# A change to a kernel

A Trainium2 kernel in Tile for eight cores. Each change is traced through the code before it is run; then its result is given, and at the end why.

## The inputs

From the reference program:

~~~python
kernel_name = 'mk_seq_postln_d2_jaxref_r8_543aa2'
~~~

The reference program's inputs, by name, type and shape, before any split over the cores:

~~~text
L0_attn_x: bfloat16 [4, 1024, 128]
L0_attn_Wq: bfloat16 [128, 128]
L0_attn_bq: bfloat16 [128]
L0_attn_Wk: bfloat16 [128, 128]
L0_attn_bk: bfloat16 [128]
L0_attn_Wv: bfloat16 [128, 128]
L0_attn_bv: bfloat16 [128]
L0_attn_Wo: bfloat16 [128, 128]
L0_attn_bo: bfloat16 [128]
L0_ffn_gate_w: bfloat16 [8, 128]
L0_ffn_w1: bfloat16 [8, 128, 448]
L0_ffn_w2: bfloat16 [8, 448, 128]
L0_ffn_w3: bfloat16 [8, 128, 448]
L1_ffn_U1: bfloat16 [128, 32]
L1_ffn_V1: bfloat16 [32, 512]
L1_ffn_b1: bfloat16 [512]
L1_ffn_U2: bfloat16 [512, 32]
L1_ffn_V2: bfloat16 [32, 128]
L1_ffn_b2: bfloat16 [128]
~~~

## The kernel

This version passes the check below.

~~~python
import numpy as np
import concourse.bass as bass
from concourse import mybir
BF = mybir.dt.bfloat16
F32 = mybir.dt.float32
ACT = mybir.ActivationFunctionType
ALU = mybir.AluOpType
AX = mybir.AxisListType
B, S, D = 4, 1024, 128
E, F = 8, 448
CAP = 320
NC = 8
EPS = 1e-5
ISQ = float(1.0 / np.sqrt(128.0))
def input_shard_spec():
    return {}
def kernel(tc, ins, outs):
    nc = tc.nc
    out = outs[0]
    x = ins["L0_attn_x"]
    import ml_dtypes
    cbf = np.zeros((128, 384), dtype=np.float32)
    cbf[:, 0:128] = np.eye(128)
    cbf[:, 128:256] = np.triu(np.ones((128, 128)))
    cbf[:, 256:384] = 1.0
    cbf_dram = nc.inline_tensor(cbf.astype(ml_dtypes.bfloat16), name="consts_bf")
    before = np.zeros((NC, NC), dtype=np.float32)
    for r in range(NC):
        before[r, :r] = 1.0
    before_dram = nc.inline_tensor(before, name="cores_before")
    with tc.manual_schedule(), tc.sbuf_pool(name="cst", bufs=1) as cst, tc.sbuf_pool(
        name="wk", bufs=2
    ) as wk, tc.sbuf_pool(name="moe", bufs=3) as moe, tc.psum_pool(name="ps", bufs=1) as ps:
        def bank(shape, dtype, k, name):
            return ps.tile(shape, dtype, name=name, tag=name, offset=2048 * k)
        pid = nc.sync.partition_id()
        xn = cst.tile([128, B, 8, 128], BF, name="xn")
        xq = cst.tile([128, B, 128], BF, name="xq")
        consts = cst.tile([128, 384], BF, name="consts")
        ident, triu, ones = consts[:, 0:128], consts[:, 128:256], consts[:, 256:384]
        before_sb = cst.tile([128, NC], F32, name="before_sb")
        wq = cst.tile([128, 128], BF, name="wq")
        wkk = cst.tile([128, 128], BF, name="wkk")
        wv = cst.tile([128, 128], BF, name="wv")
        wo = cst.tile([128, 128], BF, name="wo")
        gw = cst.tile([8, 128], BF, name="gw")
        bq = cst.tile([128, 1], BF, name="bq")
        bk = cst.tile([128, 1], BF, name="bk")
        bv = cst.tile([128, 1], BF, name="bv")
        bo = cst.tile([1, 128], BF, name="bo")
        w1 = cst.tile([128, E, F], BF, name="w1")
        w3 = cst.tile([128, E, F], BF, name="w3")
        w2 = cst.tile([128, 28, 128], BF, name="w2")
        w2m = cst.tile([128, E, 128], BF, name="w2m")
        u1 = cst.tile([128, 32], BF, name="u1")
        v1 = cst.tile([32, 512], BF, name="v1")
        u2 = cst.tile([128, 4, 32], BF, name="u2")
        v2 = cst.tile([32, 128], BF, name="v2")
        b1 = cst.tile([128, 4], BF, name="b1")
        b2 = cst.tile([1, 128], BF, name="b2")
        def load_x(eng, b):
            eng.dma_start(out=xn[:, b], in_=x[b].rearrange("(p t) d -> p t d", t=8))
        nc.scalar.dma_start(out=consts[:], in_=cbf_dram[:, :])
        load_x(nc.scalar, 0)
        nc.scalar.dma_start(out=wkk[:], in_=ins["L0_attn_Wk"][:, :])
        nc.scalar.preload_act_table_set("natural_log_exp_and_others")
        nc.sync.dma_start(
            out=xq[:], in_=x[:, bass.ds(pid * 128, 128), :].rearrange("b p d -> p b d")
        )
        nc.sync.dma_start(out=wq[:], in_=ins["L0_attn_Wq"][:, :])
        with nc.allow_non_contiguous_dma("small bias columns"):
            nc.gpsimd.dma_start(out=bk[:], in_=ins["L0_attn_bk"][:].rearrange("(p o) -> p o", o=1))
            nc.gpsimd.dma_start(out=bq[:], in_=ins["L0_attn_bq"][:].rearrange("(p o) -> p o", o=1))
        load_x(nc.sync, 1)
        nc.sync.dma_start(out=wo[:], in_=ins["L0_attn_Wo"][:, :])
        nc.sync.dma_start(out=wv[:], in_=ins["L0_attn_Wv"][:, :])
        load_x(nc.sync, 2)
        load_x(nc.sync, 3)
        posi = cst.tile([128, 8, 128], mybir.dt.int32, name="posi")
        nc.gpsimd.iota(posi[:], pattern=[[1, 8], [8, 128]], base=-S // 2, channel_multiplier=0)
        posv = posi[:].rearrange("p t n -> p (t n)")
        with nc.allow_non_contiguous_dma("small bias columns"):
            nc.gpsimd.dma_start(out=bv[:], in_=ins["L0_attn_bv"][:].rearrange("(p o) -> p o", o=1))
        nc.gpsimd.dma_start(out=bo[:], in_=ins["L0_attn_bo"][:].rearrange("(o d) -> o d", o=1))
        nc.gpsimd.dma_start(out=gw[:], in_=ins["L0_ffn_gate_w"][:, :])
        w1d, w3d = ins["L0_ffn_w1"], ins["L0_ffn_w3"]
        w2f = ins["L0_ffn_w2"][:, :, :].rearrange("e f m -> (e f) m")
        nc.gpsimd.memset(w2m[:], 0.0)
        for h in range(4):
            es = slice(2 * h, 2 * h + 2)
            nc.sync.dma_start(out=w1[:, es], in_=w1d[es].rearrange("e m f -> m e f"))
            nc.sync.dma_start(out=w3[:, es], in_=w3d[es].rearrange("e m f -> m e f"))
            nc.sync.dma_start(
                out=w2[:, 7 * h : 7 * h + 7],
                in_=w2f[896 * h : 896 * (h + 1)].rearrange("(t p) m -> p t m", p=128),
            )
            if h == 0:
                w2d = ins["L0_ffn_w2"][:, :, :].rearrange("(h two) f m -> two f h m", two=2)
                w2mv = w2m[:].rearrange("p (h two) m -> p h two m", two=2)
                nc.sync.dma_start(out=w2mv[0:64, :, 0], in_=w2d[0, 384:448])
                nc.sync.dma_start(out=w2mv[64:128, :, 1], in_=w2d[1, 0:64])
        nc.sync.dma_start(
            out=before_sb[:], in_=before_dram[bass.ds(pid, 1), :].broadcast_to([128, NC])
        )
        nc.sync.dma_start(out=u1[:], in_=ins["L1_ffn_U1"][:, :])
        nc.sync.dma_start(out=v1[:], in_=ins["L1_ffn_V1"][:, :])
        nc.sync.dma_start(out=u2[:], in_=ins["L1_ffn_U2"][:, :].rearrange("(t p) r -> p t r", p=128))
        nc.sync.dma_start(out=v2[:], in_=ins["L1_ffn_V2"][:, :])
        with nc.allow_non_contiguous_dma("small bias columns"):
            nc.sync.dma_start(out=b1[:], in_=ins["L1_ffn_b1"][:].rearrange("(t p) -> p t", p=128))
        nc.sync.dma_start(out=b2[:], in_=ins["L1_ffn_b2"][:].rearrange("(o d) -> o d", o=1))
        warm = cst.tile([128, 512], BF, name="warm")
        nc.vector.memset(warm[:], 0.0)
        eps_t = cst.tile([128, 1], F32, name="eps_t")
        nc.vector.memset(eps_t[:], EPS)
        onesf = cst.tile([33, 512], BF, name="onesf")
        nc.vector.memset(onesf[:], 1.0)
        crow = cst.tile([33, 512], BF, name="crow")
        nc.vector.memset(crow[:], 0.0)
        pos2 = cst.tile([128, S], F32, name="pos2")
        maskb = cst.tile([128, S], F32, name="maskb")
        x1 = cst.tile([128, B, 128], F32, name="x1")
        x1T = cst.tile([128, B, 128], BF, name="x1T")
        x1Tf = cst.tile([128, B, 128], F32, name="x1Tf")
        W12 = cst.tile([128, 512], BF, name="W12")
        W34 = cst.tile([128, 4, 128], BF, name="W34")
        def rstd_of(dst, var, n):
            t = wk.tile([128, n], F32, name="lnv")
            nc.scalar.activation(t[:], var, ACT.Ln, bias=eps_t[:, 0:1])
            nc.scalar.activation(dst, t[:], ACT.Exp, scale=-0.5)
        def dummy(n, k=7):
            d = bank([128, 512], F32, k, "dmy")
            for i in range(n):
                nc.tensor.matmul(d[:], warm[:, 0:128], warm[:], start=True, stop=True)
        T = {}
        def xtrans(b):
            T["xtp", b] = xtp = bank([128, S], BF, 4, f"xtp{b}")
            for t in range(8):
                nc.tensor.transpose(xtp[:, t * 128 : (t + 1) * 128], xn[:, b, t], ident)
        def xcopy(b):
            T["xT", b] = xT = wk.tile([128, S], BF, name="xT", bufs=3)
            nc.vector.tensor_copy(xT[:], T["xtp", b][:])
        def scores(b, h):
            if h == 0:
                T["sp", b] = bank([128, S], F32, 2 * (b % 2), f"sp{b}")
            sp, bs, hs = T["sp", b], slice(b * 128, (b + 1) * 128), slice(h * 512, (h + 1) * 512)
            nc.tensor.matmul(sp[:, hs], crow[:, bs], onesf[:], start=True, stop=False)
            nc.tensor.matmul(sp[:, hs], QT[:, bs], T["xT", b][:, hs], start=False, stop=True)
        def ttr(b):
            T["sm", b] = sm = wk.tile([128, S], F32, name="sm_sb")
            mx = wk.tile([128, 1], F32, name="mx")
            nc.vector.tensor_tensor_reduce(
                sm[:], T["sp", b][:], maskb[:], ISQ, -3.0e38, ALU.mult, ALU.max, accum_out=mx[:]
            )
            T["nmx", b] = nmx = wk.tile([128, 1], F32, name="nmx")
            nc.vector.tensor_scalar(nmx[:], mx[:], -1.0, None, ALU.mult)
        def expo(b):
            T["pr", b] = pr = wk.tile([128, S], BF, name="pr")
            T["sum", b] = ssum = wk.tile([128, 1], F32, name="ssum")
            nc.scalar.activation(pr[:], T["sm", b][:], ACT.Exp, bias=T["nmx", b][:, 0:1], accum_out=ssum[:])
        def ptrans(b):
            T["ptp", b] = ptp = bank([128, S], BF, 5, f"ptp{b}")
            for t in range(8):
                ts = slice(t * 128, (t + 1) * 128)
                nc.tensor.transpose(ptp[:, ts], T["pr", b][:, ts], ident)
        def pcopy(b):
            T["pT", b] = pT = wk.tile([128, S], BF, name="pT")
            if b == 3:
                nc.scalar.copy(pT[:, 0:384], T["ptp", b][:, 0:384])
                nc.vector.tensor_copy(pT[:, 384:1024], T["ptp", b][:, 384:1024])
            else:
                nc.scalar.copy(pT[:], T["ptp", b][:])
        def o1mm(b):
            T["op", b] = op = bank([128, 128], F32, 6, f"op{b}")
            for t in range(8):
                nc.tensor.matmul(
                    op[:], xn[:, b, t], T["pT", b][:, t * 128 : (t + 1) * 128], start=(t == 0), stop=(t == 7)
                )
        def o1copy(b):
            T["o1", b] = o1 = wk.tile([128, 128], BF, name="o1")
            nc.scalar.copy(o1[:], T["op", b][:])
        def ymm(b):
            T["yp", b] = yp = bank([128, 128], F32, 6, f"yp{b}")
            nc.tensor.matmul(yp[:], T["o1", b][:], WT[:], start=True, stop=True)
        def ystat(b):
            rs = wk.tile([128, 1], F32, name="rs")
            nc.vector.reciprocal(rs[:], T["sum", b][:])
            T["y", b] = y = wk.tile([128, 128], F32, name="y")
            nc.vector.scalar_tensor_tensor(y[:], T["yp", b][:], rs[:, 0:1], xb[:, b], ALU.mult, ALU.add)
            st = wk.tile([128, 6], F32, name="st")
            nc.vector.bn_stats(st[:], y[:])
            T["mv", b] = mv = wk.tile([128, 2], F32, name="mv")
            nc.vector.bn_aggr(mv[:], st[:])
        def yrstd(b):
            T["rstd", b] = rstd = wk.tile([128, 1], F32, name="rstd")
            rstd_of(rstd[:], T["mv", b][:, 1:2], 1)
        def apply(b):
            nc.vector.tensor_scalar(
                x1[:, b], T["y", b][:], T["mv", b][:, 0:1], T["rstd", b][:, 0:1], ALU.subtract, ALU.mult
            )
        def x1trans(b):
            T["xt1", b] = xt1 = bank([128, 128], F32, 7, f"xt1{b}")
            nc.tensor.transpose(xt1[:], x1[:, b], identf[:])
        def x1copy(b):
            nc.vector.tensor_copy(x1T[:, b], T["xt1", b][:])
        def x1copyf(b):
            nc.scalar.copy(x1Tf[:, b], T["xt1", b][:])
        dummy(8)
        xtrans(0)
        xcopy(0)
        tpq = bank([128, 512], BF, 5, "tpq")
        for b in range(B):
            nc.tensor.transpose(tpq[:, b * 128 : (b + 1) * 128], xq[:, b], ident)
        xqT = cst.tile([128, 512], BF, name="xqT")
        nc.vector.tensor_copy(xqT[:], tpq[:])
        fp = bank([128, 260], F32, 6, "fp")
        nc.tensor.matmul(fp[:, 0:128], wq[:], wkk[:], start=True, stop=True)
        nc.tensor.matmul(fp[:, 128:129], wkk[:], bq[:], start=True, stop=True)
        nc.tensor.matmul(fp[:, 129:130], wq[:], bk[:], start=True, stop=True)
        nc.tensor.matmul(fp[0:1, 130:131], bk[:], bq[:], start=True, stop=True)
        Aq = cst.tile([128, 128], BF, name="Aq")
        nc.vector.tensor_copy(Aq[:], fp[:, 0:128])
        rcol = cst.tile([128, 1], BF, name="rcol")
        nc.vector.tensor_copy(rcol[:], fp[:, 129:130])
        fcol = cst.tile([128, 1], F32, name="fcol")
        nc.scalar.copy(fcol[:], fp[:, 128:129])
        fbb = cst.tile([1, 1], F32, name="fbb")
        nc.scalar.copy(fbb[:], fp[0:1, 130:131])
        cp = bank([1, 512], F32, 1, "cp")
        nc.tensor.matmul(cp[:], rcol[:], xqT[:], start=True, stop=True)
        qp = bank([128, 512], F32, 0, "qp")
        nc.tensor.matmul(qp[:], Aq[:], xqT[:], start=True, stop=True)
        QT = cst.tile([128, 512], BF, name="QT")
        nc.vector.tensor_scalar(crow[0:1, :], cp[:], fbb[:, 0:1], None, ALU.add)
        cf = cst.tile([1, 512], F32, name="cf")
        nc.scalar.activation(cf[:], cp[:], ACT.Identity, bias=fbb[:, 0:1])
        nc.scalar.activation(QT[:], qp[:], ACT.Identity, bias=fcol[:, 0:1])
        nc.gpsimd.tensor_tensor(crow[32:33, :], cf[:], crow[0:1, :], ALU.subtract)
        nc.vector.scalar_tensor_tensor(pos2[:], posv, -0.5 / (S / 4) ** 2, posv, ALU.mult, ALU.mult)
        nc.scalar.activation(maskb[:], pos2[:], ACT.Exp)
        xtrans(1)
        xcopy(1)
        scores(0, 0)
        scores(0, 1)
        xtrans(2)
        ttr(0)
        xcopy(2)
        scores(1, 0)
        scores(1, 1)
        tpo = bank([128, 136], BF, 7, "tpo")
        nc.tensor.transpose(tpo[:, 0:128], wo[:], ident)
        nc.tensor.transpose(tpo[:, 128:136], gw[:], consts[0:8, 0:8])
        woT = cst.tile([128, 128], BF, name="woT")
        nc.scalar.copy(woT[:], tpo[:, 0:128])
        gT = cst.tile([128, 8], F32, name="gT")
        nc.scalar.copy(gT[:], tpo[:, 128:136])
        expo(0)
        wp = bank([128, 2, 128], F32, 6, "wp")
        nc.tensor.matmul(wp[:, 0], wv[:], woT[:], start=True, stop=True)
        nc.tensor.matmul(wp[:, 1], bv[:, 0:1].broadcast_to([128, 128]), woT[:], start=True, stop=False)
        nc.tensor.matmul(wp[:, 1], onesf[0:1, 0:128], bo[:], start=False, stop=True)
        WT = cst.tile([128, 128], BF, name="WT")
        nc.vector.tensor_copy(WT[:], wp[:, 0])
        bias_s = cst.tile([128, 1, 128], F32, name="bias_s")
        nc.vector.tensor_copy(bias_s[:, 0], wp[:, 1])
        identf = cst.tile([128, 128], F32, name="identf")
        nc.gpsimd.tensor_copy(identf[:], ident)
        xb = cst.tile([128, B, 128], F32, name="xb")
        nc.gpsimd.tensor_tensor(xb[:], xq[:], bias_s[:].broadcast_to([128, B, 128]), ALU.add)
        ttr(1)
        ptrans(0)
        scores(2, 0)
        xtrans(3)
        pcopy(0)
        expo(1)
        o1mm(0)
        scores(2, 1)
        xcopy(3)
        o1copy(0)
        ymm(0)
        ttr(2)
        ptrans(1)
        scores(3, 0)
        pcopy(1)
        ystat(0)
        expo(2)
        yrstd(0)
        o1mm(1)
        scores(3, 1)
        apply(0)
        o1copy(1)
        ymm(1)
        x1trans(0)
        ttr(3)
        ptrans(2)
        pcopy(2)
        x1copy(0)
        ystat(1)
        expo(3)
        yrstd(1)
        o1mm(2)
        apply(1)
        o1copy(2)
        x1copyf(0)
        ymm(2)
        x1trans(1)
        ystat(2)
        ptrans(3)
        x1copy(1)
        pcopy(3)
        yrstd(2)
        apply(2)
        x1copyf(1)
        o1mm(3)
        x1trans(2)
        x1copy(2)
        o1copy(3)
        ymm(3)
        x1copyf(2)
        ystat(3)
        yrstd(3)
        apply(3)
        x1trans(3)
        x1copy(3)
        x1copyf(3)
        selv = None
        R = {}
        def route_logits():
            R["lg"] = lg = bank([128, B, E], F32, 6, "lg")
            for b in range(B):
                nc.tensor.matmul(lg[:, b], x1Tf[:, b], gT[:], start=True, stop=True)
        sel = cst.tile([128, B, E], BF, name="sel")
        selv = sel[:].rearrange("p b e -> p (b e)")
        pe = cst.tile([128, B, E], F32, name="pe")
        tot = cst.tile([128, 32], BF, name="tot")
        cnt = cst.tile([128, 32], F32, name="cnt")
        wgt = cst.tile([128, B, E], F32, name="wgt")
        every = cst.tile([128, NC, 32], BF, name="every")
        tmpc = cst.tile([128, NC, 32], F32, name="tmpc")
        wfin = cst.tile([128, B, E], F32, name="wfin")
        def route_top2():
            lgs = cst.tile([128, B, E], F32, name="lgs")
            nc.vector.tensor_copy(lgs[:], R["lg"][:])
            srt = cst.tile([128, B, E], F32, name="srt")
            for b in range(B):
                nc.vector.max(srt[:, b], lgs[:, b])
            nc.vector.tensor_tensor(sel[:], lgs[:], srt[:, :, 1:2].broadcast_to([128, B, E]), ALU.is_ge)
            nc.vector.tensor_tensor(pe[:], lgs[:], srt[:, :, 0:1].broadcast_to([128, B, E]), ALU.subtract)
        def route_exp():
            nc.scalar.activation(pe[:], pe[:], ACT.Exp)
            nc.scalar.preload_act_table_set("silu_and_others")
        def route_counts():
            R["cps"] = cps = bank([128, 2, 32], F32, 7, "cps")
            nc.tensor.matmul(cps[:, 0], ones, selv, start=True, stop=True)
            nc.tensor.matmul(cps[:, 1], triu, selv, start=True, stop=True)
        def route_tot():
            nc.vector.tensor_copy(tot[:], R["cps"][:, 0])
            nc.vector.tensor_copy(cnt[:], R["cps"][:, 1])
        def route_gather():
            with tc.collective(replica_groups=[list(range(NC))], shared_outs=[every[:]], sems=1) as cc:
                (recv,) = cc.sems
                cc.remote_dma_broadcast_einops(every[:], tot[:], remote_sem=recv, repeat="R p f -> S p R f")
                cc.wait_inc(recv, 16, acquire=[every[:]])
            nc.gpsimd.tensor_tensor(
                tmpc[:], every[:], before_sb[:].rearrange("p (r o) -> p r o", o=1).broadcast_to([128, NC, 32]),
                ALU.mult,
            )
        def route_probs():
            gs = cst.tile([128, B], F32, name="gs")
            nc.vector.tensor_reduce(gs[:], pe[:], AX.X, ALU.add)
            gr = cst.tile([128, B, 1], F32, name="gr")
            nc.vector.reciprocal(gr[:, :, 0], gs[:])
            nc.vector.tensor_tensor(wgt[:], pe[:], sel[:], ALU.mult)
            nc.vector.tensor_tensor(wgt[:], wgt[:], gr[:].broadcast_to([128, B, E]), ALU.mult)
        def route_finish():
            offs = cst.tile([128, 32], F32, name="offs")
            nc.vector.tensor_reduce(offs[:], tmpc[:].rearrange("p r f -> p f r"), AX.X, ALU.add)
            nc.vector.tensor_tensor(cnt[:], offs[:], cnt[:], ALU.add)
            nc.vector.scalar_tensor_tensor(
                wfin[:].rearrange("p b e -> p (b e)"), cnt[:], float(CAP) + 0.5,
                wgt[:].rearrange("p b e -> p (b e)"), ALU.is_lt, ALU.mult,
            )
        def fold_ffn(part):
            if part == 0:
                R["tpu"] = tp = bank([32, 640], BF, 7, "tpu")
                nc.tensor.transpose(tp[:, 0:128], u1[:], ident)
                for t in range(4):
                    nc.tensor.transpose(tp[:, 128 + t * 128 : 256 + t * 128], u2[:, t], ident)
                R["uT"] = uT = cst.tile([32, 640], BF, name="uT")
                nc.scalar.copy(uT[:], tp[:])
            elif part == 1:
                uT = R["uT"]
                wp2 = bank([128, 512], F32, 7, "wp2")
                nc.tensor.matmul(wp2[:], uT[:, 0:128], v1[:], start=True, stop=True)
                nc.scalar.copy(W12[:], wp2[:])
            else:
                uT = R["uT"]
                wp3 = bank([128, 4, 128], F32, 7, "wp3")
                for t in range(4):
                    nc.tensor.matmul(
                        wp3[:, t], uT[:, 128 + t * 128 : 256 + t * 128], v2[:], start=True, stop=True
                    )
                nc.scalar.copy(W34[:], wp3[:])
        acc = cst.tile([128, B, 128], F32, name="acc")
        x1v = x1T[:].rearrange("p b t -> p (b t)")
        g, ys = {}, {}
        steps = [(h, t) for h in range(4) for t in range(7)]
        def up(i):
            h, t = steps[i]
            w1p = w1[:, 2 * h : 2 * h + 2].rearrange("p e f -> p (e f)")
            w3p = w3[:, 2 * h : 2 * h + 2].rearrange("p e f -> p (e f)")
            cs = slice(t * 128, (t + 1) * 128)
            h1 = bank([128, 512], F32, i % 2, f"h1_{i}")
            h3 = bank([128, 512], F32, 2 + i % 3, f"h3_{i}")
            nc.tensor.matmul(h1[:], w1p[:, cs], x1v, start=True, stop=True)
            nc.tensor.matmul(h3[:], w3p[:, cs], x1v, start=True, stop=True)
            s = moe.tile([128, 512], BF, name="s")
            nc.scalar.activation(s[:], h1[:], ACT.Silu)
            T["h3", i], T["s", i] = h3, s
        def gate(i):
            g[i] = gt = moe.tile([128, 512], BF, name="gt", bufs=4)
            nc.vector.tensor_tensor(gt[:], T["h3", i][:], T["s", i][:], ALU.mult)
        def down(i):
            h, t = steps[i]
            for e in range(2):
                if (e == 0 and t > 3) or (e == 1 and t < 3):
                    continue
                first, last = t == 3 * e, t == 3 + 3 * e
                ee = 2 * h + e
                if first:
                    ys[ee] = bank([128, B, 128], F32, 5 + e, f"y{ee}")
                rhs = w2m[:, ee] if t == 3 else w2[:, 7 * h + t]
                for b in range(B):
                    nc.tensor.matmul(
                        ys[ee][:, b], g[i][:, b * 128 : (b + 1) * 128], rhs,
                        start=(first and b == 0), stop=last, skip_group_check=True,
                    )
        def combine(ee):
            y = ys[ee]
            if ee == E - 1:
                for b in range(B):
                    nc.vector.scalar_tensor_tensor(
                        acc[:, b], y[:, b], wfin[:, b, ee : ee + 1], acc[:, b], ALU.mult, ALU.add
                    )
                return
            tm = moe.tile([128, B, 128], F32, name="tm")
            if ee % 2 == 1:
                for b in range(B):
                    nc.scalar.activation(tm[:, b], y[:, b], ACT.Copy, scale=wfin[:, b, ee : ee + 1])
            else:
                nc.vector.tensor_tensor(tm[:], y[:], wfin[:, :, ee : ee + 1].broadcast_to([128, B, 128]), ALU.mult)
            nc.gpsimd.tensor_tensor(acc[:], (x1 if ee == 0 else acc)[:], tm[:], ALU.add)
        route_logits()
        route_top2()
        route_exp()
        for i in range(len(steps) + 2):
            if i < len(steps):
                up(i)
                gate(i)
            if i == 0:
                route_counts()
                route_tot()
                route_gather()
            if i == 1:
                route_probs()
            if i == 5:
                route_finish()
            if i in (9, 10, 11):
                fold_ffn(i - 9)
            if i >= 2:
                down(i - 2)
                h, t = steps[i - 2]
                if t == 3:
                    combine(2 * h)
                if t == 6 and h < 3:
                    combine(2 * h + 1)
            if i == len(steps) - 1:
                nc.scalar.preload_act_table_set("natural_log_exp_and_others")
        combine(7)
        def layernorm(src, dst, name, on_act):
            st = cst.tile([128, 4, 6], F32, name="st" + name)
            mv = cst.tile([128, 4, 2], F32, name="mv" + name)
            for b in range(4):
                nc.vector.bn_stats(st[:, b], src[:, b])
            for b in range(4):
                nc.vector.bn_aggr(mv[:, b], st[:, b])
            rstd = cst.tile([128, 4], F32, name="rs" + name)
            rstd_of(rstd[:], mv[:, :, 1], 4)
            nmr = cst.tile([128, 4], F32, name="nmr" + name)
            nc.vector.scalar_tensor_tensor(nmr[:], mv[:, :, 0], -1.0, rstd[:], ALU.mult, ALU.mult)
            for b in range(4):
                if b >= 4 - on_act:
                    nc.scalar.activation(
                        dst[:, b], src[:, b], ACT.Identity, bias=nmr[:, b : b + 1], scale=rstd[:, b : b + 1]
                    )
                else:
                    nc.vector.tensor_scalar(
                        dst[:, b], src[:, b], mv[:, b, 0:1], rstd[:, b : b + 1], ALU.subtract, ALU.mult
                    )
            return mv, rstd
        x2 = cst.tile([128, B, 128], BF, name="x2")
        mv2, rs2 = layernorm(acc, x2, "a", 2)
        sc = cst.tile([128, 16], F32, name="sc")
        scm = sc[:].rearrange("p (i j) -> p i j", j=4)
        dg = cst.tile([128, 4], F32, name="dg")
        nc.vector.scalar_tensor_tensor(dg[:], mv2[:, :, 1], float(np.sqrt(128.0)), rs2[:], ALU.mult, ALU.mult)
        nc.vector.tensor_tensor(sc[:, 0:16:5], dg[:], rs2[:], ALU.mult)
        for i, j in ((0, 1), (0, 2), (1, 2), (0, 3), (1, 3), (2, 3)):
            junk = wk.tile([128, 128], BF, name="junk")
            nc.vector.tensor_tensor_reduce(
                junk[:], x2[:, i], x2[:, j], ISQ, 0.0, ALU.mult, ALU.add, accum_out=scm[:, i, j : j + 1],
            )
            if i == j - 1:
                nc.gpsimd.tensor_copy(scm[:, j, 0:j], scm[:, 0:j, j])
        smx = cst.tile([128, 4, 1], F32, name="smx")
        nc.vector.tensor_reduce(smx[:, :, 0], scm, AX.X, ALU.max)
        se = cst.tile([128, 16], F32, name="se")
        sem = se[:].rearrange("p (i j) -> p i j", j=4)
        nc.vector.tensor_tensor(sem, scm, smx[:].broadcast_to([128, 4, 4]), ALU.subtract)
        nc.scalar.activation(se[:], se[:], ACT.Exp)
        ss = cst.tile([128, 4], F32, name="ss")
        nc.vector.tensor_reduce(ss[:], sem, AX.X, ALU.add)
        sr = cst.tile([128, 4, 1], F32, name="sr")
        nc.vector.reciprocal(sr[:, :, 0], ss[:])
        sa = cst.tile([128, 4, 4], F32, name="sa")
        nc.vector.tensor_tensor(sa[:], sem, sr[:].broadcast_to([128, 4, 4]), ALU.mult)
        ap = bank([128, B, 128], F32, 5, "ap")
        apv = ap[:].rearrange("p b d -> p (b d)")
        nc.tensor.matmul(apv, ident, x2[:].rearrange("p b d -> p (b d)"), start=True, stop=False)
        aws = []
        for j in range(4):
            aw = wk.tile([128, B, 128], BF, name="aw", bufs=4)
            if j == 3:
                for i in range(4):
                    nc.scalar.activation(aw[:, i], x2[:, j], ACT.Copy, scale=sa[:, i, j : j + 1])
            elif j == 2:
                nc.gpsimd.tensor_tensor(
                    aw[:], x2[:, j : j + 1].broadcast_to([128, B, 128]),
                    sa[:, :, j : j + 1].broadcast_to([128, B, 128]), ALU.mult,
                )
            else:
                for i in range(4):
                    nc.vector.tensor_scalar(aw[:, i], x2[:, j], sa[:, i, j : j + 1], None, ALU.mult)
            aws.append(aw)
        for n, j in enumerate((0, 2, 3, 1)):
            nc.tensor.matmul(apv, ident, aws[j][:].rearrange("p b d -> p (b d)"), start=False, stop=(n == 3))
        x3 = cst.tile([128, B, 128], BF, name="x3")
        layernorm(ap, x3, "b", 1)
        nc.scalar.preload_act_table_set("gelu_apprx_tanh_and_others")
        tp3 = bank([128, 512], BF, 6, "tp3")
        for b in range(B):
            nc.tensor.transpose(tp3[:, b * 128 : (b + 1) * 128], x3[:, b], ident)
        x3T = cst.tile([128, 512], BF, name="x3T")
        nc.vector.tensor_copy(x3T[:], tp3[:])
        yf = bank([128, 4, 128], F32, 4, "yf")
        x3v = x3T[:].rearrange("p (n j) -> p j n", j=4)
        for t in range(4):
            hp = bank([128, 512], F32, t, f"hp{t}")
            nc.tensor.matmul(hp[:], W12[:, t * 128 : (t + 1) * 128], x3T[:], start=True, stop=True)
            T["hT", t] = hT = wk.tile([128, 512], BF, name="hT", bufs=4)
            nc.scalar.activation(hT[:], hp[:], ACT.Gelu_apprx_tanh, bias=b1[:, t : t + 1])
        nc.scalar.preload_act_table_set("natural_log_exp_and_others")
        for j in range(4):
            nc.tensor.matmul(yf[:, j], x3v[:, j], ident, start=(j == 0), stop=False, skip_group_check=True)
            nc.tensor.matmul(yf[:, j], onesf[0:1, 0:128], b2[:], start=False, stop=False, skip_group_check=True)
        for t in range(4):
            hv = T["hT", t][:].rearrange("p (n j) -> p j n", j=4)
            for j in range(4):
                nc.tensor.matmul(yf[:, j], hv[:, j], W34[:, t], start=False, stop=(t == 3), skip_group_check=True)
        fin = cst.tile([128, 4, 128], BF, name="fin")
        layernorm(yf, fin, "c", 2)
        res = cst.tile([128, NC, 512], BF, name="res")
        with tc.collective(replica_groups=[list(range(NC))], shared_outs=[res[:]], sems=1) as cc:
            (recv,) = cc.sems
            cc.remote_dma_broadcast_einops(
                res[:], fin[:].rearrange("p j d -> p (j d)"), remote_sem=recv, repeat="R p f -> S p R f"
            )
            cc.wait_inc(recv, 16, acquire=[res[:]])
        for b in range(B):
            eng = nc.sync if b % 2 == 0 else nc.scalar
            eng.dma_start(
                out=out[b].rearrange("(r q j) d -> q r (j d)", r=NC, j=4),
                in_=res[32 * b : 32 * (b + 1)],
            )
~~~

## The check

Each version is built for the chip and then run in the instruction-level simulator with its race detector on. The run must end, and the outputs must be finite and agree with the reference within bounds. A version can fail by a data race, a semaphore race, a deadlock, NaN or inf, wrong values, a read of memory that it has not written, or a refusal by the build. The simulator fills memory that was never written with NaN and refuses most reads of bytes that still belong to an earlier tile. Tile gives a tile its slot at its first write; tiles of one tag take their slots in the order in which the code first writes them, while other ready work may be reordered; a deadlock over slots is found when the kernel is built.

## Change 1, to the kernel above

~~~diff
--- before.py
+++ after.py
@@ -33,7 +33,6 @@
     ) as wk, tc.sbuf_pool(name="moe", bufs=3) as moe, tc.psum_pool(name="ps", bufs=1) as ps:
         def bank(shape, dtype, k, name):
             return ps.tile(shape, dtype, name=name, tag=name, offset=2048 * k)
-        pid = nc.sync.partition_id()
         xn = cst.tile([128, B, 8, 128], BF, name="xn")
         xq = cst.tile([128, B, 128], BF, name="xq")
         consts = cst.tile([128, 384], BF, name="consts")
@@ -60,14 +59,15 @@
         b2 = cst.tile([1, 128], BF, name="b2")
         def load_x(eng, b):
             eng.dma_start(out=xn[:, b], in_=x[b].rearrange("(p t) d -> p t d", t=8))
-        nc.scalar.dma_start(out=consts[:], in_=cbf_dram[:, :])
-        load_x(nc.scalar, 0)
+        load_x(nc.sync, 0)
+        pid = nc.sync.partition_id()
+        nc.scalar.dma_start(out=consts[:, 0:128], in_=cbf_dram[:, 0:128])
+        nc.scalar.dma_start(out=wq[:], in_=ins["L0_attn_Wq"][:, :])
         nc.scalar.dma_start(out=wkk[:], in_=ins["L0_attn_Wk"][:, :])
         nc.scalar.preload_act_table_set("natural_log_exp_and_others")
         nc.sync.dma_start(
             out=xq[:], in_=x[:, bass.ds(pid * 128, 128), :].rearrange("b p d -> p b d")
         )
-        nc.sync.dma_start(out=wq[:], in_=ins["L0_attn_Wq"][:, :])
         with nc.allow_non_contiguous_dma("small bias columns"):
             nc.gpsimd.dma_start(out=bk[:], in_=ins["L0_attn_bk"][:].rearrange("(p o) -> p o", o=1))
             nc.gpsimd.dma_start(out=bq[:], in_=ins["L0_attn_bq"][:].rearrange("(p o) -> p o", o=1))
@@ -76,6 +76,7 @@
         nc.sync.dma_start(out=wv[:], in_=ins["L0_attn_Wv"][:, :])
         load_x(nc.sync, 2)
         load_x(nc.sync, 3)
+        nc.sync.dma_start(out=consts[:, 128:384], in_=cbf_dram[:, 128:384])
         posi = cst.tile([128, 8, 128], mybir.dt.int32, name="posi")
         nc.gpsimd.iota(posi[:], pattern=[[1, 8], [8, 128]], base=-S // 2, channel_multiplier=0)
         posv = posi[:].rearrange("p t n -> p (t n)")
@@ -113,12 +114,12 @@
         nc.vector.memset(warm[:], 0.0)
         eps_t = cst.tile([128, 1], F32, name="eps_t")
         nc.vector.memset(eps_t[:], EPS)
-        onesf = cst.tile([33, 512], BF, name="onesf")
+        onesf = cst.tile([1, 128], BF, name="onesf")
         nc.vector.memset(onesf[:], 1.0)
-        crow = cst.tile([33, 512], BF, name="crow")
-        nc.vector.memset(crow[:], 0.0)
         pos2 = cst.tile([128, S], F32, name="pos2")
+        nc.vector.scalar_tensor_tensor(pos2[:], posv, -0.5 / (S / 4) ** 2, posv, ALU.mult, ALU.mult)
         maskb = cst.tile([128, S], F32, name="maskb")
+        nc.scalar.activation(maskb[:], pos2[:], ACT.Exp)
         x1 = cst.tile([128, B, 128], F32, name="x1")
         x1T = cst.tile([128, B, 128], BF, name="x1T")
         x1Tf = cst.tile([128, B, 128], F32, name="x1Tf")
@@ -144,8 +145,8 @@
             if h == 0:
                 T["sp", b] = bank([128, S], F32, 2 * (b % 2), f"sp{b}")
             sp, bs, hs = T["sp", b], slice(b * 128, (b + 1) * 128), slice(h * 512, (h + 1) * 512)
-            nc.tensor.matmul(sp[:, hs], crow[:, bs], onesf[:], start=True, stop=False)
-            nc.tensor.matmul(sp[:, hs], QT[:, bs], T["xT", b][:, hs], start=False, stop=True)
+            nc.tensor.matmul(sp[:, hs], QT[:, bs], T["xT", b][:, hs], start=True, stop=False)
+            nc.tensor.matmul(sp[:, hs], qT[:, bs], bk[:, 0:1].broadcast_to([128, 512]), start=False, stop=True)
         def ttr(b):
             T["sm", b] = sm = wk.tile([128, S], F32, name="sm_sb")
             mx = wk.tile([128, 1], F32, name="mx")
@@ -178,7 +179,7 @@
                 )
         def o1copy(b):
             T["o1", b] = o1 = wk.tile([128, 128], BF, name="o1")
-            nc.scalar.copy(o1[:], T["op", b][:])
+            nc.vector.tensor_copy(o1[:], T["op", b][:])
         def ymm(b):
             T["yp", b] = yp = bank([128, 128], F32, 6, f"yp{b}")
             nc.tensor.matmul(yp[:], T["o1", b][:], WT[:], start=True, stop=True)
@@ -194,54 +195,53 @@
         def yrstd(b):
             T["rstd", b] = rstd = wk.tile([128, 1], F32, name="rstd")
             rstd_of(rstd[:], T["mv", b][:, 1:2], 1)
-        def apply(b):
-            nc.vector.tensor_scalar(
+        def apply(b, eng=nc.vector):
+            eng.tensor_scalar(
                 x1[:, b], T["y", b][:], T["mv", b][:, 0:1], T["rstd", b][:, 0:1], ALU.subtract, ALU.mult
             )
         def x1trans(b):
-            T["xt1", b] = xt1 = bank([128, 128], F32, 7, f"xt1{b}")
+            T["xt1", b] = xt1 = bank([128, 128], F32, 7 if b % 2 == 0 else 4, f"xt1{b}")
             nc.tensor.transpose(xt1[:], x1[:, b], identf[:])
         def x1copy(b):
-            nc.vector.tensor_copy(x1T[:, b], T["xt1", b][:])
+            eng = nc.vector.tensor_copy if b == 3 else nc.scalar.copy
+            eng(x1T[:, b], T["xt1", b][:])
         def x1copyf(b):
             nc.scalar.copy(x1Tf[:, b], T["xt1", b][:])
-        dummy(8)
+        dummy(6)
         xtrans(0)
         xcopy(0)
-        tpq = bank([128, 512], BF, 5, "tpq")
+        tpq = bank([128, 640], BF, 5, "tpq")
+        nc.tensor.transpose(tpq[:, 512:640], wq[:], ident)
+        fp = bank([128, 129], F32, 6, "fp")
+        nc.tensor.matmul(fp[:, 0:128], wq[:], wkk[:], start=True, stop=True)
+        nc.tensor.matmul(fp[:, 128:129], wkk[:], bq[:], start=True, stop=True)
+        dummy(1)
         for b in range(B):
             nc.tensor.transpose(tpq[:, b * 128 : (b + 1) * 128], xq[:, b], ident)
         xqT = cst.tile([128, 512], BF, name="xqT")
-        nc.vector.tensor_copy(xqT[:], tpq[:])
-        fp = bank([128, 260], F32, 6, "fp")
-        nc.tensor.matmul(fp[:, 0:128], wq[:], wkk[:], start=True, stop=True)
-        nc.tensor.matmul(fp[:, 128:129], wkk[:], bq[:], start=True, stop=True)
-        nc.tensor.matmul(fp[:, 129:130], wq[:], bk[:], start=True, stop=True)
-        nc.tensor.matmul(fp[0:1, 130:131], bk[:], bq[:], start=True, stop=True)
+        wqT = cst.tile([128, 128], BF, name="wqT")
+        nc.scalar.copy(wqT[:], tpq[:, 512:640])
         Aq = cst.tile([128, 128], BF, name="Aq")
+        fcol = cst.tile([128, 1], F32, name="fcol")
         nc.vector.tensor_copy(Aq[:], fp[:, 0:128])
-        rcol = cst.tile([128, 1], BF, name="rcol")
-        nc.vector.tensor_copy(rcol[:], fp[:, 129:130])
-        fcol = cst.tile([128, 1], F32, name="fcol")
+        nc.vector.tensor_copy(xqT[:], tpq[:, 0:512])
         nc.scalar.copy(fcol[:], fp[:, 128:129])
-        fbb = cst.tile([1, 1], F32, name="fbb")
-        nc.scalar.copy(fbb[:], fp[0:1, 130:131])
-        cp = bank([1, 512], F32, 1, "cp")
-        nc.tensor.matmul(cp[:], rcol[:], xqT[:], start=True, stop=True)
-        qp = bank([128, 512], F32, 0, "qp")
+        qp = bank([128, 512], F32, 2, "qp")
         nc.tensor.matmul(qp[:], Aq[:], xqT[:], start=True, stop=True)
+        cp = bank([128, 512], F32, 3, "cp")
+        nc.tensor.matmul(cp[:], wqT[:], xqT[:], start=True, stop=True)
         QT = cst.tile([128, 512], BF, name="QT")
-        nc.vector.tensor_scalar(crow[0:1, :], cp[:], fbb[:, 0:1], None, ALU.add)
-        cf = cst.tile([1, 512], F32, name="cf")
-        nc.scalar.activation(cf[:], cp[:], ACT.Identity, bias=fbb[:, 0:1])
-        nc.scalar.activation(QT[:], qp[:], ACT.Identity, bias=fcol[:, 0:1])
-        nc.gpsimd.tensor_tensor(crow[32:33, :], cf[:], crow[0:1, :], ALU.subtract)
-        nc.vector.scalar_tensor_tensor(pos2[:], posv, -0.5 / (S / 4) ** 2, posv, ALU.mult, ALU.mult)
-        nc.scalar.activation(maskb[:], pos2[:], ACT.Exp)
+        qT = cst.tile([128, 512], BF, name="qT")
+        nc.scalar.activation(QT[:, 0:128], qp[:, 0:128], ACT.Identity, bias=fcol[:, 0:1])
+        bqf = cst.tile([128, 1], F32, name="bqf")
+        nc.gpsimd.tensor_copy(bqf[:], bq[:])
+        nc.vector.tensor_scalar(qT[:, 0:128], cp[:, 0:128], bqf[:, 0:1], None, ALU.add)
         xtrans(1)
-        xcopy(1)
         scores(0, 0)
         scores(0, 1)
+        nc.scalar.activation(QT[:, 128:512], qp[:, 128:512], ACT.Identity, bias=fcol[:, 0:1])
+        xcopy(1)
+        nc.vector.tensor_scalar(qT[:, 128:512], cp[:, 128:512], bqf[:, 0:1], None, ALU.add)
         xtrans(2)
         ttr(0)
         xcopy(2)
@@ -254,11 +254,11 @@
         nc.scalar.copy(woT[:], tpo[:, 0:128])
         gT = cst.tile([128, 8], F32, name="gT")
         nc.scalar.copy(gT[:], tpo[:, 128:136])
-        expo(0)
         wp = bank([128, 2, 128], F32, 6, "wp")
         nc.tensor.matmul(wp[:, 0], wv[:], woT[:], start=True, stop=True)
         nc.tensor.matmul(wp[:, 1], bv[:, 0:1].broadcast_to([128, 128]), woT[:], start=True, stop=False)
-        nc.tensor.matmul(wp[:, 1], onesf[0:1, 0:128], bo[:], start=False, stop=True)
+        nc.tensor.matmul(wp[:, 1], onesf[:], bo[:], start=False, stop=True)
+        expo(0)
         WT = cst.tile([128, 128], BF, name="WT")
         nc.vector.tensor_copy(WT[:], wp[:, 0])
         bias_s = cst.tile([128, 1, 128], F32, name="bias_s")
@@ -274,55 +274,53 @@
         pcopy(0)
         expo(1)
         o1mm(0)
+        o1copy(0)
         scores(2, 1)
         xcopy(3)
-        o1copy(0)
         ymm(0)
+        ystat(0)
         ttr(2)
         ptrans(1)
         scores(3, 0)
         pcopy(1)
-        ystat(0)
+        yrstd(0)
+        apply(0, nc.gpsimd)
         expo(2)
-        yrstd(0)
         o1mm(1)
+        o1copy(1)
         scores(3, 1)
-        apply(0)
-        o1copy(1)
+        x1trans(0)
+        x1copy(0)
+        x1copyf(0)
         ymm(1)
-        x1trans(0)
+        ystat(1)
         ttr(3)
         ptrans(2)
         pcopy(2)
-        x1copy(0)
-        ystat(1)
+        yrstd(1)
+        apply(1, nc.gpsimd)
         expo(3)
-        yrstd(1)
         o1mm(2)
-        apply(1)
         o1copy(2)
-        x1copyf(0)
         ymm(2)
         x1trans(1)
         ystat(2)
+        yrstd(2)
         ptrans(3)
+        pcopy(3)
         x1copy(1)
-        pcopy(3)
-        yrstd(2)
         apply(2)
+        o1mm(3)
+        o1copy(3)
+        x1trans(2)
+        ymm(3)
         x1copyf(1)
-        o1mm(3)
-        x1trans(2)
         x1copy(2)
-        o1copy(3)
-        ymm(3)
-        x1copyf(2)
         ystat(3)
         yrstd(3)
+        nc.scalar.preload_act_table_set("silu_and_others")
+        x1copyf(2)
         apply(3)
-        x1trans(3)
-        x1copy(3)
-        x1copyf(3)
         selv = None
         R = {}
         def route_logits():
@@ -347,8 +345,8 @@
             nc.vector.tensor_tensor(sel[:], lgs[:], srt[:, :, 1:2].broadcast_to([128, B, E]), ALU.is_ge)
             nc.vector.tensor_tensor(pe[:], lgs[:], srt[:, :, 0:1].broadcast_to([128, B, E]), ALU.subtract)
         def route_exp():
-            nc.scalar.activation(pe[:], pe[:], ACT.Exp)
-            nc.scalar.preload_act_table_set("silu_and_others")
+            R["th"] = th = cst.tile([128, B, E], F32, name="th")
+            nc.scalar.activation(th[:], pe[:], ACT.Tanh, scale=0.5)
         def route_counts():
             R["cps"] = cps = bank([128, 2, 32], F32, 7, "cps")
             nc.tensor.matmul(cps[:, 0], ones, selv, start=True, stop=True)
@@ -366,6 +364,10 @@
                 ALU.mult,
             )
         def route_probs():
+            th = R["th"]
+            nc.vector.tensor_scalar(pe[:], th[:], -1.0, 1.0, ALU.mult, ALU.add)
+            nc.vector.reciprocal(pe[:], pe[:])
+            nc.vector.scalar_tensor_tensor(pe[:], th[:], 1.0, pe[:], ALU.add, ALU.mult)
             gs = cst.tile([128, B], F32, name="gs")
             nc.vector.tensor_reduce(gs[:], pe[:], AX.X, ALU.add)
             gr = cst.tile([128, B, 1], F32, name="gr")
@@ -405,18 +407,19 @@
         x1v = x1T[:].rearrange("p b t -> p (b t)")
         g, ys = {}, {}
         steps = [(h, t) for h in range(4) for t in range(7)]
-        def up(i):
+        def up_mm(i, b0=0, b1=4):
             h, t = steps[i]
             w1p = w1[:, 2 * h : 2 * h + 2].rearrange("p e f -> p (e f)")
             w3p = w3[:, 2 * h : 2 * h + 2].rearrange("p e f -> p (e f)")
-            cs = slice(t * 128, (t + 1) * 128)
-            h1 = bank([128, 512], F32, i % 2, f"h1_{i}")
-            h3 = bank([128, 512], F32, 2 + i % 3, f"h3_{i}")
-            nc.tensor.matmul(h1[:], w1p[:, cs], x1v, start=True, stop=True)
-            nc.tensor.matmul(h3[:], w3p[:, cs], x1v, start=True, stop=True)
-            s = moe.tile([128, 512], BF, name="s")
-            nc.scalar.activation(s[:], h1[:], ACT.Silu)
-            T["h3", i], T["s", i] = h3, s
+            cs, bs = slice(t * 128, (t + 1) * 128), slice(b0 * 128, b1 * 128)
+            if b0 == 0:
+                T["h1", i] = bank([128, 512], F32, i % 2, f"h1_{i}")
+                T["h3", i] = bank([128, 512], F32, 2 + i % 3, f"h3_{i}")
+            for h_, w in ((T["h1", i], w1p), (T["h3", i], w3p)):
+                nc.tensor.matmul(h_[:, bs], w[:, cs], x1v[:, bs], start=True, stop=True, skip_group_check=True)
+        def silu(i):
+            T["s", i] = s = moe.tile([128, 512], BF, name="s")
+            nc.scalar.activation(s[:], T["h1", i][:], ACT.Silu)
         def gate(i):
             g[i] = gt = moe.tile([128, 512], BF, name="gt", bufs=4)
             nc.vector.tensor_tensor(gt[:], T["h3", i][:], T["s", i][:], ALU.mult)
@@ -437,46 +440,67 @@
                     )
         def combine(ee):
             y = ys[ee]
-            if ee == E - 1:
-                for b in range(B):
-                    nc.vector.scalar_tensor_tensor(
-                        acc[:, b], y[:, b], wfin[:, b, ee : ee + 1], acc[:, b], ALU.mult, ALU.add
-                    )
-                return
             tm = moe.tile([128, B, 128], F32, name="tm")
+            def add():
+                nc.gpsimd.tensor_tensor(acc[:], (x1 if ee == 0 else acc)[:], tm[:], ALU.add)
+            def piece(bs):
+                def run():
+                    for b in bs:
+                        nc.scalar.activation(tm[:, b], y[:, b], ACT.Copy, scale=wfin[:, b, ee : ee + 1])
+                return run
             if ee % 2 == 1:
-                for b in range(B):
-                    nc.scalar.activation(tm[:, b], y[:, b], ACT.Copy, scale=wfin[:, b, ee : ee + 1])
-            else:
-                nc.vector.tensor_tensor(tm[:], y[:], wfin[:, :, ee : ee + 1].broadcast_to([128, B, 128]), ALU.mult)
-            nc.gpsimd.tensor_tensor(acc[:], (x1 if ee == 0 else acc)[:], tm[:], ALU.add)
-        route_logits()
-        route_top2()
-        route_exp()
-        for i in range(len(steps) + 2):
-            if i < len(steps):
-                up(i)
-                gate(i)
-            if i == 0:
+                return [piece((0, 1)), piece((2, 3)), add]
+            nc.vector.tensor_tensor(tm[:], y[:], wfin[:, :, ee : ee + 1].broadcast_to([128, B, 128]), ALU.mult)
+            add()
+            return []
+        up_mm(0, 0, 3)
+        up_mm(1, 0, 3)
+        x1trans(3)
+        x1copy(3)
+        x1copyf(3)
+        later = []
+        n = len(steps)
+        for i in range(n + 2):
+            if i < n:
+                up_mm(i, 3 if i < 2 else 0)
+            if i == 1:
+                route_logits()
+                route_top2()
+                route_exp()
+            if i < n:
+                silu(i)
+            if i == 1:
                 route_counts()
                 route_tot()
                 route_gather()
-            if i == 1:
+                gate(0)
+                gate(1)
                 route_probs()
-            if i == 5:
+            elif 1 < i < n:
+                gate(i)
+            if i == 6:
                 route_finish()
             if i in (9, 10, 11):
                 fold_ffn(i - 9)
+            if i == n - 1:
+                nc.scalar.preload_act_table_set("natural_log_exp_and_others")
+            if later:
+                later.pop(0)()
             if i >= 2:
                 down(i - 2)
                 h, t = steps[i - 2]
                 if t == 3:
-                    combine(2 * h)
+                    if h == 0:
+                        first = lambda: combine(0)
+                        later += [lambda: None, lambda: later.extend(combine(0))]
+                    else:
+                        later += combine(2 * h)
                 if t == 6 and h < 3:
-                    combine(2 * h + 1)
-            if i == len(steps) - 1:
-                nc.scalar.preload_act_table_set("natural_log_exp_and_others")
-        combine(7)
+                    later += combine(2 * h + 1)
+        for b in range(B):
+            nc.vector.scalar_tensor_tensor(
+                acc[:, b], ys[7][:, b], wfin[:, b, 7:8], acc[:, b], ALU.mult, ALU.add
+            )
         def layernorm(src, dst, name, on_act):
             st = cst.tile([128, 4, 6], F32, name="st" + name)
             mv = cst.tile([128, 4, 2], F32, name="mv" + name)
~~~

### Trace

1. Hunks, in order.
- `pid` moves below `load_x(nc.sync, 0)`. `consts` is loaded in two DMAs, columns 0:128 on scalar and 128:384 on sync. `wq` goes to the scalar queue.
- `onesf` shrinks to [1,128] and `crow` goes. `pos2`/`maskb` move up.
- `scores`: the `crow` matmul becomes `qT` against a broadcast `bk`.
- `o1copy` goes to vector. `apply` may run on gpsimd. `xt1` alternates banks 7 and 4. `x1copy` is on scalar except b=3.
- Prologue: `tpq` is [128,640] in bank 5, `fp` [128,129] in bank 6, a second `dummy(1)` in bank 7, `qp` in bank 2, `cp` in bank 3, and `wqT`, `qT`, `bqf` are new.
- The attention pipeline is reordered.
- Routing uses Tanh. The expert loop splits `up` into `up_mm` and `silu`, and combines are deferred through `later`.

2. Early loads. Does anything read `consts` columns 128:384 unwritten? `ident` and `consts[0:8, 0:8]` lie in 0:128. `triu` and `ones` are first read in `route_counts`, long after the sync DMA in program order, so Tile gives that read its wait. `pid` is defined before its two uses, `xq` and `before_dram`.

3. Leftover uses of removed names. `crow`, `cf`, `rcol` and `fbb` have no remaining reader. `onesf[0:1, 0:128]` with `b2` and `onesf[:]` with `bo` both fit [1,128]. `maskb` reads `pos2`, which reads `posv`; the iota is written earlier in the text. SBUF falls: `crow` 1024, `cf` 2048 and 768 of `onesf` leave, while `qT` 1024, `wqT` 256, `th` 128 and `bqf` arrive.

4. Algebra of the score bias. Formerly the row was (wqᵀbk)·x + bk·bq. Now `cp = matmul(wqT, xqT)` gives wqT.T @ xqT = wq·x, with the output dim on partitions; `bqf` is added per partition; then `qT[:, bs]` as lhsT against `bk` repeated over 512 columns gives (wq·x+bq)·bk for each query row. These are equal. The old hi/lo split kept more bits; does bf16 `qT` lose too much? Its rounding is about 2^-9 per term over 128 terms, the same size as that already in `QT`, also bf16. Both operands are bf16 in SBUF, and the zero step is a free-dim step. The first matmul has `start=True, stop=False`, the second `stop=True`, and each 512-column half is one bank.

5. Prologue banks. `tpq` holds 640×2 = 1280 B. Transposes of `wq` and `xq` never accumulate. Scalar reads `tpq[:, 512:640]` while vector reads `tpq[:, 0:512]`: could the two engines collide in bank 5? The Trainium skill, on PSUM, warns that two reads by different engines in one bank and quadrant collide; Tile serializes any same-bank pair of engines within a tensor, so these are ordered. The same covers `Aq` and `fcol` in bank 6. `qp` and `cp` have different banks, and `scores(0)` writes banks 0 and 1.

6. Does `sp1` (banks 2 and 3) overwrite `qp`/`cp` too soon? The reads `QT[:, 128:512]` and `qT[:, 128:512]` come before `scores(1, 0)` in the text, and `scores(1)` needs their outputs as well. `scores(0)` reads only `QT`/`qT` columns 0:128, both written just before it.

7. Slot cycles in attention: a cycle needs a new tile's first write ahead of the old tile's last access.
- Bank 4: `xcopy(1)` precedes `xtrans(2)`, `xcopy(2)` precedes `xtrans(3)`, and `xcopy(3)` precedes `x1trans(1)`.
- Bank 5: `pcopy(0)` precedes `ptrans(1)`, and so on to `pcopy(2)` before `ptrans(3)`.
- Bank 6: each `o1copy(b)` precedes `ymm(b)`, and `ystat(b)` precedes `o1mm(b+1)`; for b=2, `ystat(2)` stands before `o1mm(3)`.
- Bank 7: `dmy` twice, then `tpo`, then `xt10`, whose two copies stand before `x1trans(2)`.
- `wk` bufs=2: `ystat(0)` releases `ssum` 0 before `expo(2)`, `ystat(1)` releases 1 before `expo(3)`; `apply(0)` precedes `ystat(2)` and `apply(1)` precedes `ystat(3)` for `y`, `mv` and `rstd`.
No inversion appears.

8. `apply(0, nc.gpsimd)` and `apply(1, nc.gpsimd)`: `y`, `mv`, `rstd` and `x1` are all SBUF float32, so the no-PSUM rule for GpSimd is kept. `bqf` is an SBUF-to-SBUF copy.

9. Split `up`. `up_mm(0, 0, 3)` writes columns 0:384 of banks 0 and 2, `up_mm(1, 0, 3)` of banks 1 and 3; they read `x1v[:, 0:384]`, written by `x1copy(0..2)` above. Later `up_mm(0, 3)` writes 384:512 with `start=True`. Does that destroy the first 384 columns? `first_mm` clears only bits over the bank, not data, according to the skill's PSUM page, and nothing accumulates afterwards. `silu(0)` and `gate(0)` read after all 512 are written. `xt13` takes bank 4 and is copied out before `h3_2` (2+2 = 4) at i=2.

10. Loop trips. i=0: `silu(0)`. i=1: logits in bank 6, top-2, Tanh, `silu(1)`, counts in bank 7, then gates 0 and 1. i=2: `h1_2` in bank 0 after `silu(0)`. i=3: `h3_3` in bank 2 after `gate(0)`. `gt` with bufs=4 reuses slot 0 at `gate(4)`, after `down(0)` at i=2. `lg` is finished before `ys[1]` opens at i=5; `cps` before `tpu` at i=9.

11. `later`. i=5 appends an empty step and the lambda; i=6 runs `route_finish` and pops the empty step; i=7 runs `combine(0)`, so `wfin` is already written. `ys[2]` takes bank 5 at i=9. Expert 1: appended at i=8, pieces at 9 and 10, add at 11; `ys[3]` takes bank 6 at i=12, and `combine(2)` comes at the end of 12. Expert 3: 16, 17, 18, with `ys[5]` at 19. Expert 5: 23, 24, 25, with `ys[7]` at 26 and `combine(6)` at 26. The last trips, i=28 and 29, finish `ys[7]`, then vector adds it once. Every expert is added once, in order; the list ends empty.

12. Tanh form. `th` = tanh(z/2) with z ≤ 0, so 1−th lies in [1,2] and (1+th)/(1−th) = exp(z). No zero divisor arises. `pe` is rewritten on vector after scalar has read it. Whether Tanh sits in `silu_and_others` the Trainium skill does not say, but the build puts in any load needed. `yrstd(3)` precedes the silu preload, and the log/exp preload follows `silu(27)`.

13. Weighing. No race, cycle or unwritten read was found. The riskiest new access is the late partial write into `h1`/`h3`, closed by `silu(i)` coming after `up_mm(i, 3 if i < 2 else 0)`; the remaining doubt is bf16 `qT` near a top-2 tie. The forecast is a pass.

Verdict before the run: it passes the check (chance of passing: 85 in 100).

### Result

The version passed the check.

## Why change 1 passed

A near version deadlocked:

~~~text
concourse.bass_interp.DeadlockException: Deadlock detected!
Tile xt12_483 (needed by I-484, InstMatmult from kernel.py::204) is waiting for a slot of tag 'xt12' (without tag= or offset=, a tile's tag is its name) of pool 'ps' (bufs=1); live tiles on the bytes of that tag's free slots: xt11_444.
If tiles on the same bytes must be live at the same time, give one of them other bytes, for example with offset= or a larger ring window.
Core 0, ins I-486, InstMatmult from kernel.py::185 deadlocked waiting for instruction I-484, InstMatmult from kernel.py::204 to start in instruction I-486
[cut]
~~~

From that version to this one:

~~~diff
--- before.py
+++ after.py
@@ -201,5 +201,5 @@
             )
         def x1trans(b):
-            T["xt1", b] = xt1 = bank([128, 128], F32, 7, f"xt1{b}")
+            T["xt1", b] = xt1 = bank([128, 128], F32, 7 if b % 2 == 0 else 4, f"xt1{b}")
             nc.tensor.transpose(xt1[:], x1[:, b], identf[:])
         def x1copy(b):
@@ -315,9 +315,9 @@
         x1trans(2)
         ymm(3)
+        x1copyf(1)
         x1copy(2)
         ystat(3)
         yrstd(3)
         nc.scalar.preload_act_table_set("silu_and_others")
-        x1copyf(1)
         x1copyf(2)
         apply(3)
~~~

`x1trans(2)` comes just before `ymm(3)` on TensorE, so its bank must be released without help from anything behind `ymm(3)`. Here `7 if b % 2 == 0 else 4` puts xt12 over xt10, whose readers `x1copy(0)` and `x1copyf(0)` come long before. xt11 lies in bank 4, and `x1copyf(1)` stands before `yrstd(3)`, ahead of xt13.

In the near version all four were in bank 7, and `x1copyf(1)` followed `yrstd(3)` and the silu preload. The message gives xt12 waiting while xt11 is live, and a matmul, I-486, held behind I-484. The latter is the `x1trans(2)` transpose; I-486, at line 185, is `ymm(3)`, counting lines back from the first hunk. The rest follows from the code: `ymm(3)` feeds `ystat(3)`, which feeds `yrstd(3)`, and ScalarE reaches `x1copyf(1)` only after that, so the cycle closes. A shorter cycle is there too: `x1copy(2)`, a ScalarE copy that also stood ahead of `x1copyf(1)`, reads xt12 itself.

The rule comes from the message: a tile cannot start on bytes where another is live. The Trainium skill adds that ScalarE queues are strict FIFO and matmuls start in program order. By the code either edit alone opens the cycle (not run). The kernel before the change kept bank 7 throughout, but had `x1copyf(1)` before `x1trans(2)`.

The trace in hindsight. Step 7 decided it: its test, a new tile's first write ahead of the old tile's last access, is the one that catches the near version, and "whose two copies stand before `x1trans(2)`" is the closing fact for xt10 and xt12. It leaves the xt11 to xt13 pair in bank 4 unlisted; `x1copy(1)` and `x1copyf(1)` both precede `x1trans(3)`, so the conclusion holds. The bank, slot and trip counts recount correctly. Step 12 left the Tanh table and step 13 the bf16 `qT` accuracy open; the passing run settles the accuracy for the simulator and these inputs, not for a chip, and does not show which table set holds Tanh.

To carry over. When copies out of PSUM are reordered, check for each tile placed on the same bank that the old tile's last reader is not queued behind work that needs the new tile's first write or an instruction following it on TensorE.
